# A change to a kernel

A Trainium2 kernel in raw Bass. Each change is traced through the code before it is run; then its result is given, and at the end why.

## The inputs

From the reference program:

~~~python
kernel_name = 'mk_prb_d1_jaxref_r4_58ec1c'
~~~

The reference program's inputs, by name, type and shape:

~~~text
L0_attn_inputs_q: float32 [16, 512, 256]
L0_attn_Wq: float32 [256, 256]
L0_attn_bq: float32 [256]
L0_attn_Wk: float32 [256, 256]
L0_attn_bk: float32 [256]
L0_attn_Wv: float32 [256, 256]
L0_attn_bv: float32 [256]
L0_attn_Wo: float32 [256, 256]
L0_attn_bo: float32 [256]
L0_ffn_w_in: float32 [1024, 256]
L0_ffn_w_out: float32 [256, 512]
L0_ffn_w1: float32 [1024, 256]
L0_ffn_w2: float32 [8, 256, 512]
L0_ffn_wg: float32 [2, 256]
L0_ffn_we: float32 [8, 256]
L0_ffn_gb: float32 [2]
L0_ffn_eb: float32 [8]
~~~

## The kernel

This version passes the check below. Parts that the changes do not touch are left out, as marked.

~~~python
import numpy as np
import concourse.bass as bass
from concourse import mybir
from contextlib import ExitStack
def layer_program(nc, x, w_k, w_v, w_q, w_o, w_in, w_out, w_exp, w_rt, b_q, b_kl, b_vo,
                  c_stay, c_round, out):
    f32, f32r, bf16, i32 = mybir.dt.float32, mybir.dt.float32r, mybir.dt.bfloat16, mybir.dt.int32
    ALU = mybir.AluOpType
    ACT = mybir.ActivationFunctionType
    AX = mybir.AxisListType.X
    P = 128
    B, S, D = 16, 512, 256
    N = B * S
    TB = S // P
    DC = D // P
    HC = 4
    E = 8
# ... lines 18 to 22 left out
    NT = NH * TB
# ... lines 24 to 29 left out
    H1 = 512
    W1 = 2 * 1024
    UNIT = E * HC * D // B
    KS = 7
# ... lines 34 to 39 stand in the diff
            return ctx.enter_context(nc.sbuf_tensor(name, shape, dt))
        def sem(name):
            return ctx.enter_context(nc.semaphore(name))
        def pair(name, shape):
            return sb(name + "_hi", shape, f32r), sb(name + "_lo", shape, f32r)
        KL = D + 10
        wkv_hi, wkv_lo = pair("wkv", [P, DC, KL + D])
        wq_hi, wq_lo = pair("wq", [P, DC, D])
        win_hi, win_lo = pair("win", [P, DC, 1024])
        wout_hi, wout_lo = pair("wout", [P, HC, D])
        wexp_hi, wexp_lo = pair("wexp", [P, W1 + B * UNIT])
        wo = sb("wo", [P, DC, D], f32)
        wstage = sb("wstage", [P, 1024], f32)
        xt = sb("xt", [P, TB, D], f32)
        res = sb("res", [P, TB, D], f32)
        xn = xt
        xnT_hi, xnT_lo = pair("xnT", [P, DC, S])
        kb = sb("kb", [P, TB, D], f32)
        expt = sb("expt", [P, 2, 512], f32)
        relut = sb("relut", [P, 2, 512], f32)
        phik = sb("phik", [P, TB, D], f32)
        v = sb("v", [P, TB, DC, P + 1], f32)
        qn = kb[:, :, :].rearrange("p t n -> p (t n)").rearrange("p (c s) -> p c s", c=DC)
        phiq = sb("phiq", [P, DC, S], f32)
        qn_hi, qn_lo = pair("qn", [P, DC, S])
        gated = sb("gated", [P, 2, S], f32)
        h_hi, h_lo = pair("h", [P, HC, S])
        m_hi, m_lo = pair("m", [P, DC, D])
        NROW = 16 + 4 * NSLOT
        stay = sb("stay", [P, 2 * P + DC * 32 + NROW + 11], f32)
        ident = stay[:, 0:P]
# ... lines 71 to 84 left out
        bvo = sb("bvo", [P, 2 * D], f32)
        bv, bo = bvo[:, 0:D].rearrange("p (c n) -> p c n", c=DC), bvo[:, D:2 * D]
# ... lines 87 to 93 left out
        kvm = relut[:, 0, 0:DC * P].rearrange("p (c n) -> p c n", c=DC)
        kvT = relut[:, 1, 0:DC * P].rearrange("p (c n) -> p c n", c=DC)
# ... lines 96 to 116 left out
        fill = wexp_hi[:, W1 + B * UNIT - 4 * CAP // P:].bitcast(i32).rearrange("p (n w) -> p n w", w=4)
# ... lines 118 to 124 left out
        ends = wstage[0:1, 4 * NT:4 * NT + NSLOT].bitcast(i32)
        zeros = wstage[:, 512:1024]
        tab = wstage[:, 0:4 * NT].bitcast(i32).rearrange("p (n w) -> p n w", w=4)
        cur = sb("cur", [P, 2, TB, 4], i32)
# ... lines 129 to 134 stand in the diff
        rh_hi = [xnT_hi[:, n, :].rearrange("p (j k) -> p j k", j=HC) for n in range(2)] + [h_hi[:, n, :].rearrange("p (j k) -> p j k", j=HC) for n in range(2)]
        rh_lo = [xnT_lo[:, n, :].rearrange("p (j k) -> p j k", j=HC) for n in range(2)] + [h_lo[:, n, :].rearrange("p (j k) -> p j k", j=HC) for n in range(2)]
        ring = [res[:, t, :] for t in range(TB)] + [relut[:, t // 2, (t % 2) * D:(t % 2 + 1) * D] for t in range(TB)]
        pair_mask = crow[:, 0:16]
# ... lines 139 to 148 left out
        bank = [ctx.enter_context(nc.psum_tensor(f"bank{i}", [P, 512], f32)) for i in range(8)]
# ... lines 150 to 169 left out
        t_done = sem("t_done")
# ... lines 171 to 173 left out
        hid_done = sem("hid_done")
        rh_done = sem("rh_done")
        acc_done = sem("acc_done")
        rt_done = sem("rt_done")
        nb_done = sem("nb_done")
        m_done = sem("m_done")
        y_done = sem("y_done")
        info_done = sem("info_done")
        thi = sem("thi")
# ... lines 183 to 187 left out
        sil_rdy = sem("sil_rdy")
        rsil_rdy = sem("rsil_rdy")
        hhi_rdy = sem("hhi_rdy")
        qhi_rdy = sem("qhi_rdy")
# ... lines 192 to 197 stand in the diff
        phiq_rdy = sem("phiq_rdy")
        lg_rdy = sem("lg_rdy")
        oh_rdy = sem("oh_rdy")
        gate_rdy = sem("gate_rdy")
        rg_rdy = sem("rg_rdy")
        kvm_rdy = sem("kvm_rdy")
# ... lines 204 to 207 left out
        qn_rdy = sem("qn_rdy")
        qlo_rdy = sem("qlo_rdy")
        mlo_rdy = sem("mlo_rdy")
        base_rdy = sem("base_rdy")
# ... lines 212 to 220 left out
        res_rdy = sem("res_rdy")
        hlo_rdy = sem("hlo_rdy")
        row_st = sem("row_st")
        hs_st = sem("hs_st")
# ... lines 225 to 236 left out
        def wait(e, s, n):
            if not isinstance(n, int) or n > 0:
                e.wait_ge(s, n)
        def wait_apart(e, s, n):
            wait(e, s, n)
            if not isinstance(n, int):
                e.sem_inc(passed, 1)
# ... lines 244 to 246 left out
        def first_row(b):
            return isinstance(b, int) and b == 0
# ... lines 249 to 257 left out
        stage_kv = [
            (by_chunk(flat(kb)[:, 0:DC * D], D), w_k, wkv_hi[:, :, 0:D], wkv_lo[:, :, 0:D]),
            (wrt_f, w_rt, wkv_hi[:, :, D:KL], wkv_lo[:, :, D:KL]),
            (by_chunk(flat(kb)[:, DC * D:2 * DC * D], D), w_v, wkv_hi[:, :, KL:KL + D], wkv_lo[:, :, KL:KL + D]),
        ]
        stage_q = [(by_chunk(expt[:, 0, :], D), w_q, wq_hi[:, :, :], wq_lo[:, :, :])]
        stage_in = [
            (flat(res), w_in[:, 0, :], win_hi[:, 0, :], win_lo[:, 0, :]),
            (flat(phiq), w_in[:, 1, :], win_hi[:, 1, :], win_lo[:, 1, :]),
# ... lines 267 to 270 left out
        stage_out = [(by_chunk(wstage[:, :], D), w_out, wout_hi[:, :, :], wout_lo[:, :, :])]
        def out_rows(b):
            return out[bass.ds(b * S, S), :].rearrange("(t p) d -> p t d", p=P)
# ... lines 274 to 279 left out
        def pieces(e, at, t, first):
            for i in range(first, first + 2):
                e.dma_start(hb[t][32 * i:32 * i + 32, :].rearrange("p (b f) -> p b f", b=TB),
                            h_d[bass.ds(at, P), i * P:(i + 1) * P].rearrange("(b p) f -> p b f", b=TB)).then_inc(h_ld[t], 16)
        @block.sync
        def _(sp):
            sp.dma_start(xt[:, :, :], x[0, :, :].rearrange("(t p) d -> p t d", p=P)).then_inc(x_ld, 16)
            def loads(done, pairs, stage):
                for to, of in [(buf, of) for buf, of, _, _ in stage] + pairs:
                    sp.dma_start(to, of).then_inc(done, 16)
# ... lines 290 to 293 left out
            loads(out_w_ld, [(bvo[:, :], b_vo), (wo[:, :, :], w_o)], [])
            sp.wait_ge(fill_set, 2)
            for c in range(NCLS):
                sp.dma_start(tab_d[c * CAP:(c + 1) * CAP, :].rearrange("(p n) w -> p n w", p=P), fill[:, :, :]).then_inc(fill_st, 16)
# ... lines 298 to 304 stand in the diff
                else:
                    wait_apart(sp, base_rdy, DC * b)
                    sp.dma_start(out_rows(b - 1), res[:, :, :]).then_inc(base_st, 16)
                    wait_apart(sp, base_st, 16 * b)
                sp.dma_start(res[:, :, :], x_rows(b)).then_inc(r_ld, 16)
                if first_row(b):
                    sp.wait_ge(w1_split, 1)
                    loads(out_w_ld, [], stage_out)
                    sp.wait_ge(ffn_split, 3)
# ... lines 314 to 319 stand in the diff
            for n in range(NCLS + 1):
                if n < NCLS:
                    g, k = divmod(n, NCLS // 2)
                    j, i = PAIRS[k]
                    end = sp.value_load(ends[0:1, 16 * g + 4 * j + i:16 * g + 4 * j + i + 1], min_val=0, max_val=SENT)
# ... lines 325 to 327 left out
                sp.dma_start(h_d[tail, :], zeros).then_inc(zero_st, 16)
            sp.wait_ge(wexp_split, B)
            sp.wait_ge(infoi_rdy, 1)
            sp.wait_ge(zero_st, 16 * (NCLS + 1))
# ... lines 332 to 338 stand in the diff
                for t in range(TB):
                    at = rows_at[t]
                    if first_row(q) and t == 2:
                        sp.wait_ge(qlo_rdy, DC * B)
                    wait_apart(sp, tr_done, TB * q + t - 3)
                    pieces(sp, at, t, 0)
                    sp.dma_start(tab[:, bass.ds(q * TB + t, 1), :].rearrange("p t w -> p (t w)"),
                                 tab_d[bass.ds(at, P), :]).then_inc(tab_ld, 16)
            tiles_in(0)
            sp.wait_ge(base_rdy, DC * B)
            sp.dma_start(out_rows(B - 1), res[:, :, :]).then_inc(base_st, 16)
            with sp.Fori(1, NH) as q:
# ... lines 351 to 361 stand in the diff
            def hidden(j, banks):
                for half in range(2):
                    lo = half * 512 + j * P
                    for c in range(DC):
                        mm = mm3(pe, bank[banks[half]][:, :], win_hi[:, c, lo:lo + P], win_lo[:, c, lo:lo + P],
                                 xnT_hi[:, c, :], xnT_lo[:, c, :], c == 0, c == DC - 1)
                mm.then_inc(hid_done, 1)
            def routed(t, banks):
                for half in range(2):
                    for c in range(DC):
                        mm = mm3(pe, bank[banks[half]][:, :], xnT_hi[:, c, t * P:(t + 1) * P], xnT_lo[:, c, t * P:(t + 1) * P],
                                 w1_hi[:, c, half * H1:(half + 1) * H1], w1_lo[:, c, half * H1:(half + 1) * H1], c == 0, c == DC - 1)
                mm.then_inc(rh_done, 1)
            def batch(b, last):
                for t in range(TB):
                    if t == 0:
                        wait(pe, rg_rdy, TB * b)
                    x_hi, x_lo = xnT_hi[:, :, t * P:(t + 1) * P], xnT_lo[:, :, t * P:(t + 1) * P]
                    for c in range(DC):
                        if t == 0:
                            pe.wait_ge(tlo, DC * b + c + 1)
                        mm = mm3(pe, bank[t][:, 0:KL], x_hi[:, c, :], x_lo[:, c, :],
                                 wkv_hi[:, c, 0:KL], wkv_lo[:, c, 0:KL], c == 0, c == DC - 1)
                    mm.then_inc(k_done, 1)
                    if t == 2:
                        pe.wait_ge(kb_rdy, TB * b + 1)
                    for c in range(DC):
                        mm = mm3(pe, bank[7 if t < 2 else 0][:, (t % 2) * D:(t % 2 + 1) * D], x_hi[:, c, :], x_lo[:, c, :],
                                 wkv_hi[:, c, KL:KL + D], wkv_lo[:, c, KL:KL + D], t % 2 == 0 and c == 0, c == DC - 1, True)
                    if t % 2 == 1:
                        mm.then_inc(v_done, 1)
                if first_row(b):
                    pe.wait_ge(w_split, 2)
                for o in range(DC):
                    if o == 1:
                        wait(pe, base_rdy, DC * b - 1)
                    for c in range(DC):
                        mm = mm3(pe, bank[4 + o][:, :], wq_hi[:, c, o * P:(o + 1) * P], wq_lo[:, c, o * P:(o + 1) * P],
                                 xnT_hi[:, c, :], xnT_lo[:, c, :], c == 0, c == DC - 1)
                    mm.then_inc(q_done, 1)
                if first_row(b):
                    pe.wait_ge(ffn_split, 2)
                    pe.wait_ge(const_set, 1)
                wait(pe, base_rdy, DC * b)
# ... lines 406 to 409 left out
                for c in range(DC):
                    for t in range(TB):
                        mm = pe.matmul(bank[2][:, c * (P + 1):(c + 1) * (P + 1)], phik[:, t, c * P:(c + 1) * P], v[:, t, c, :],
                                       start=(c == 0 and t == 0), stop=(t == TB - 1), skip_group_check=True)
                mm.then_inc(acc_done, 1)
# ... lines 415 to 420 left out
                W = NSLOT
                pe.matmul(bank[5][:, 256:256 + TB * W], triones[:, 0, :], oh[:, :, :].rearrange("p t c -> p (t c)"),
                          start=True, stop=False, skip_group_check=True)
                for n in range(TB, 0, -1):
                    o = 256 + (TB + 1 - n) * W
                    mm = pe.matmul(bank[5][:, o:o + n * W], triones[:, 1, :], oh[:, 0:n, :].rearrange("p t c -> p (t c)"),
                                   start=False, stop=(n == 1), skip_group_check=True)
                mm.then_inc(rt_done, 1)
                pe.wait_ge(phiq_rdy, DC * (b + 1))
                pe.wait_ge(kstep, KS * b + 2)
                pe.wait_ge(gate_rdy, HC * b + 1)
                for c in range(DC):
                    for t in range(TB):
                        mm = pe.matmul(bank[6][32 * t:32 * t + 32, 0:P], khead[:, c, :], phiq[:, c, t * P:(t + 1) * P],
                                       start=(c == 0), stop=(c == DC - 1))
                mm.then_inc(nb_done, 1)
                pe.wait_ge(gate_rdy, HC * b + 2)
# ... lines 438 to 440 left out
                if first_row(b):
                    pe.wait_ge(out_w_ld, 16 * 3)
                pe.wait_ge(kvT_rdy, b + 1)
                for c in range(DC):
                    mm = pe.matmul(bank[4][:, c * D:(c + 1) * D], kvT[:, c, :], wo[:, c, :], start=True, stop=True)
                mm.then_inc(m_done, 1)
# ... lines 447 to 449 left out
                for c in range(DC):
                    mm = pe.matmul(bank[(6, 2)[c]][:, :], spread[:, c, :], qn_hi[:, 1, :], start=True, stop=True)
                    mm.then_inc(nb_done, 1)
                pe.wait_ge(rg_rdy, TB * b + 3)
                hidden(2, (3, 7))
                if last:
                    pe.wait_ge(info_rdy, 1)
                    pe.wait_ge(rank_rd, B)
                    for n in range(3):
                        mm = pe.matmul(bank[5][0:1, n * NT:(n + 1) * NT], info[0:NT, n:n + 1], ident[0:NT, 0:NT],
                                       start=True, stop=True)
# ... lines 461 to 470 stand in the diff
                if first_row(b):
                    pe.wait_ge(ffn_split, 3)
                if last:
                    pe.wait_ge(infoi_rdy, 1)
                for js in ((0, 1), (2,)):
                    pe.wait_ge(hlo_rdy, HC * b + js[-1] + 1)
                    for t in range(TB):
# ... lines 478 to 483 stand in the diff
                    for c in range(DC):
                        mm3(pe, y(t), qn_hi[:, c, t * P:(t + 1) * P], qn_lo[:, c, t * P:(t + 1) * P],
                            m_hi[:, c, :], m_lo[:, c, :], False, False, True)
                    mm = mm3(pe, y(t), h_hi[:, 3, t * P:(t + 1) * P], h_lo[:, 3, t * P:(t + 1) * P],
                             wout_hi[:, 3, :], wout_lo[:, 3, :], False, True, True)
# ... lines 489 to 495 stand in the diff
            pe.wait_ge(infoi_rdy, 1)
            pe.wait_ge(rsil_rdy, TB * B)
            pe.wait_ge(rg_rdy, TB * B)
            expert_regs = [nc.alloc_registers(f"expert{n}", [mybir.EngineType.PE]) for n in range(2 * GT)]
            def experts_in(q, half):
                nc.regs_load(expert_regs[2 * TB * half:2 * TB * (half + 1)],
                             experts_i[:, bass.ds(q * TB, TB), :].rearrange("p t n -> p (t n)"))
            def group(g, last):
                tiles = LAST_TILES if last else GT
                for t in range(tiles):
                    at = [nc.snap(r, [mybir.EngineType.PE], min_val=0, max_val=(E - 1) * HC * D)
                          for r in expert_regs[2 * t:2 * t + 2]]
                    wait(pe, ysum, GT * g + t - 7)
                    if first_row(g) and t in (5, 6):
                        pe.wait_ge(base_rdy, DC * B - 6 + t)
                    pe.wait_ge(tlo2, GT * g + t + 1)
                    for n in range(2):
                        for j in range(HC):
                            off = at[n] + (W1 + j * D)
                            mm = mm3(pe, bank[t][:, n * D:(n + 1) * D], rh_hi[t % TB][:, j, :], rh_lo[t % TB][:, j, :],
                                     wexp_hi[:, bass.ds(off, D)], wexp_lo[:, bass.ds(off, D)],
                                     n == 0 and j == 0, j == HC - 1, True)
                        if n == 0 and t % TB == 0 and not last:
                            experts_in(2 * g + t // TB + 1, 1 - t // TB)
                    mm.then_inc(sw_done, 1)
            experts_in(0, 0)
            rounds(pe, group, NG)
        @block.scalar
        def _(act):
# ... lines 525 to 536 stand in the diff
                act.activation(gated[:, j % 2, :], bank[gate_bank][:, :], ACT.Silu).then_inc(sil_rdy, 1)
            def high(b, j):
                act.wait_ge(gate_rdy, HC * b + j + 1)
                act.copy(h_hi[:, j, :], gated[:, j % 2, :]).then_inc(hhi_rdy, 1)
            def routed_silu(b, t, gate_bank):
                act.wait_ge(rh_done, TB * b + t + 1)
                act.activation(hs[t], bank[gate_bank][:, :], ACT.Silu).then_inc(rsil_rdy, 1)
            def batch(b, last):
                if first_row(b):
                    act.wait_ge(w_split, 2)
                    act.wait_ge(const_set, 1)
                for i in range(2):
                    act.wait_ge(v_done, 2 * b + i + 1)
                    wait(act, acc_done, b)
                    act.copy(v[:, 2 * i:2 * i + 2, :, 0:P],
                             bank[7 if i == 0 else 0][:, :].rearrange("p (t c n) -> p t c n", t=2, c=DC)).then_inc(v_rdy, 1)
                    act.wait_ge(kb_rdy, TB * b + 2 * i + 2)
                    wait(act, hs_st, 16 * TB * b)
# ... lines 555 to 560 left out
                for o in range(DC):
                    act.wait_ge(q_done, DC * b + o + 1)
                    act.wait_ge(phik_rdy, 2 * b + o + 1)
                    act.activation(expt[:, o, :], bank[4 + o][:, :], ACT.Relu, bias=nbq[:, o:o + 1], scale=-1.0).then_inc(neg_rdy, 1)
                    act.activation(relut[:, o, :], bank[4 + o][:, :], ACT.Relu, bias=bq[:, o:o + 1])
                    act.wait_ge(neg_rdy, 4 * b + o + 3)
                    act.activation(expt[:, o, :], expt[:, o, :], ACT.Exp, scale=-1.0).then_inc(eq_rdy, 1)
                wait(act, y_done, DC * b)
                if first_row(b):
# ... lines 570 to 580 left out
                act.copy(m_hi[:, :, :].rearrange("p c n -> p (c n)"), bank[4][:, :]).then_inc(mhi_rdy, 1)
                routed_silu(b, 3, 0)
                for c in range(DC):
                    act.wait_ge(qn_rdy, DC * b + c + 1)
                    act.copy(qn_hi[:, c, :], qn[:, c, :]).then_inc(qhi_rdy, 1)
# ... lines 586 to 588 left out
                high(b, 3)
                if not last:
                    t_high(b + 1)
            act.wait_ge(kv_w_ld, 16 * 4)
# ... lines 593 to 599 stand in the diff
            high_parts(stage_w1[:1])
            rounds(act, batch, B)
            def high_tile(t, g):
                act.wait_ge(tr_done, GT * g + t + 1)
                wait(act, sw_done, GT * g + t - 3)
                act.copy(rh_hi[t % TB], hT[t % 2]).then_inc(thi2, 1)
            def group(g, last):
                tiles = LAST_TILES if last else GT
                if not last:
                    rows_at = rows_of(mybir.EngineType.Activation, g * GT + TB, GT)
                for t in range(tiles):
                    if not first_row(g) or t > 0:
                        if first_row(g) and t == 2:
                            act.wait_ge(y_done, DC * B)
                        high_tile(t, g)
                    if not last:
                        pieces(act, rows_at[t], t % TB, 2)
# ... lines 617 to 623 stand in the diff
            act.wait_ge(hid_done, HC * B)
            act.wait_ge(rh_done, TB * B)
            high_tile(0, 0)
            act.wait_ge(qlo_rdy, DC * B)
# ... lines 628 to 631 left out
        def _(dve):
# ... lines 633 to 641 left out
            def norm(b):
                dve.wait_ge(x_ld, 16 * (b + 1))
                for t in range(TB):
                    ins = dve.bn_stats(stats[:, t, :], xt[:, t, :])
                link(ins)
                if not isinstance(b, int):
                    dve.sem_inc(passed, 1)
                for t in range(TB):
                    ins = dve.bn_aggr(mv[:, t, :], stats[:, t, :])
                link(ins)
                dve.tensor_scalar(var[:, :], mv[:, :, 1], EPS_LN, None, ALU.add).then_inc(var_rdy, 1)
            def normalise(b):
                dve.wait_ge(rstd_rdy, b + 1)
# ... lines 655 to 664 stand in the diff
                link(dve.tensor_reduce(lmax[:, :, 1:3], lg[:, :, 2:10].rearrange("p t (g e) -> p t g e", g=2), AX, ALU.max))
                dve.tensor_tensor(lg[:, :, 0:2], lg[:, :, 0:2], lmax[:, :, 0:1].broadcast_to([P, TB, 2]), ALU.subtract)
                l8 = lg[:, :, 2:10].rearrange("p t (g e) -> p t g e", g=2)
                dve.tensor_tensor(l8, l8, lmax[:, :, 1:3].unsqueeze(3).broadcast_to([P, TB, 2, 4]), ALU.subtract).then_inc(lg_rdy, 1)
            wj = w4[:, :, :].unsqueeze(3).broadcast_to([P, TB, 4, 4])
            wi = w4[:, :, :].unsqueeze(2).broadcast_to([P, TB, 4, 4])
            def probabilities(b):
                dve.wait_ge(ex_rdy, b + 1)
                dve.tensor_tensor(gsum[:, :], ex[:, :, 0], ex[:, :, 1], ALU.add)
                link(dve.tensor_tensor(gg[:, :, 1], ex[:, :, 1], ex[:, :, 0], ALU.is_gt))
                link(dve.tensor_scalar(gg[:, :, 0], gg[:, :, 1], -1.0, 1.0, ALU.mult, ALU.add))
                g4 = gg[:, :, :].unsqueeze(3).broadcast_to([P, TB, 2, 4])
                link(dve.tensor_tensor(exs[:, :, :, :], ex[:, :, 2:10].rearrange("p t (g e) -> p t g e", g=2), g4, ALU.mult))
                link(dve.tensor_tensor(w4[:, :, :], exs[:, :, 0, :], exs[:, :, 1, :], ALU.add))
                link(dve.tensor_reduce(esum[:, :], w4[:, :, :], AX, ALU.add))
# ... lines 680 to 682 left out
            def best_two(b):
# ... lines 684 to 687 left out
                link(dve.tensor_tensor(cmp[:, :, :, :], cmp[:, :, :, :], cmq[:, :, :, :], ALU.add))
                link(dve.tensor_reduce(win[:, :, :], cmp[:, :, :, :], AX, ALU.add))
# ... lines 690 to 697 left out
            rank_bank = bank[5][:, 256:256 + 5 * NSLOT].rearrange("p (t c) -> p t c", c=NSLOT)
            def ranks_in(b):
                dve.wait_ge(rt_done, b + 1)
                dve.tensor_tensor(rank[:, :, :], rank_bank, run[:, :].unsqueeze(1).broadcast_to([P, TB + 1, NSLOT]),
                                  ALU.add).then_inc(rank_rd, 1)
            def table_rows(b):
                wait(dve, row_st, 16 * TB * b)
                wait(dve, hs_st, 16 * TB * b)
# ... lines 706 to 711 left out
                link(dve.tensor_reduce(wts[:, :, 1], q, AX, ALU.add))
                dve.tensor_reduce(pos[:, :], rank[:, 0:TB, :], AX, ALU.add)
# ... lines 714 to 717 left out
                link(dve.tensor_reduce(wts[:, :, 2], q, AX, ALU.add))
                dve.tensor_scalar(tok[:, :], tok[:, :], float(S), None, ALU.add).then_inc(row_rdy, 1)
            def gate(b, j, up_bank):
                dve.wait_ge(sil_rdy, HC * b + j + 1)
                dve.tensor_tensor(gated[:, j % 2, :], gated[:, j % 2, :], bank[up_bank][:, :], ALU.mult).then_inc(gate_rdy, 1)
            def routed_gate(b, t, up_bank):
                dve.wait_ge(rsil_rdy, TB * b + t + 1)
                dve.tensor_tensor(hs[t], hs[t], bank[up_bank][:, :], ALU.mult).then_inc(rg_rdy, 1)
            def batch(b, last):
                start(LN_LINKS + PER * b)
                def k_in(t):
                    dve.wait_ge(k_done, TB * b + t + 1)
                    dve.tensor_tensor(kb[:, t, :], bank[t][:, 0:D], bk, ALU.add)
                    dve.tensor_tensor(lg[:, t, :], bank[t][:, D:KL], brt, ALU.add).then_inc(kb_rdy, 1)
                def phi_k(i):
                    dve.wait_ge(ek_rdy, 2 * b + i + 1)
                    wait(dve, acc_done, b)
                    wait(dve, hs_st, 16 * TB * b)
# ... lines 736 to 743 stand in the diff
                probabilities(b)
                wait(dve, rt_done, b)
                best_two(b)
                if first_row(b):
                    dve.wait_ge(ffn_split, 2)
                for o in range(DC):
                    dve.wait_ge(eq_rdy, DC * b + o + 1)
                    wait(dve, nb_done, 3 * (b - 1) + 1)
                    dve.tensor_tensor(phiq[:, o, :], expt[:, o, :], relut[:, o, :], ALU.add).then_inc(phiq_rdy, 1)
                acc = bank[2][:, 0:DC * (P + 1)].rearrange("p (c n) -> p c n", c=DC)
                if first_row(b):
# ... lines 755 to 762 left out
                for c in range(DC):
                    ins = dve.scalar_tensor_tensor(kvm[:, c, :], bv[:, c, :], ksum[:, c:c + 1], acc[:, c, 0:P],
                                                   ALU.mult, ALU.add)
                ins.then_inc(kstep, 1)
                dve.wait_ge(kstep, KS * b + 3)
# ... lines 768 to 781 stand in the diff
                dve.wait_ge(kstep, KS * b + 4)
                dve.reciprocal(rn, rn).then_inc(kstep, 1)
                dve.wait_ge(kstep, KS * b + 5)
                dve.tensor_copy(rhigh.bitcast(f32r), rn).then_inc(kstep, 1)
                dve.wait_ge(kstep, KS * b + 6)
                dve.scalar_tensor_tensor(rn, rhigh, low_row, rn, ALU.mult, ALU.add).then_inc(kstep, 1)
                dve.wait_ge(kstep, KS * b + 7)
                dve.tensor_tensor(rdiag, rn.unsqueeze(1).broadcast_to([P, TB, P]),
# ... lines 790 to 797 stand in the diff
                dve.tensor_tensor(m_lo[:, :, :].rearrange(mflat), bank[4][:, :], m_hi[:, :, :].rearrange(mflat).bitcast(f32),
                                  ALU.subtract).then_inc(mlo_rdy, 1)
                routed_gate(b, 3, 1)
# ... lines 801 to 808 stand in the diff
                    dve.tensor_tensor(qn_lo[:, c, :], qn[:, c, :], qn_hi[:, c, :].bitcast(f32), ALU.subtract).then_inc(qlo_rdy, 1)
                if last:
# ... lines 811 to 829 stand in the diff
                def step(ins):
                    ins.then_inc(t_link, 1)
                    steps[0] += 1
                    dve.wait_ge(t_link, steps[0])
                step(dve.scalar_tensor_tensor(cnt_i[:, :], run[:, :], float(P - 1), slot_row, ALU.add, ALU.subtract))
# ... lines 835 to 838 left out
                while k < NSLOT:
                    step(dve.tensor_tensor(sums[:, 1 - a, NSLOT:], sums[:, a, NSLOT:],
                                           sums[:, a, NSLOT - k:2 * NSLOT - k], ALU.add))
# ... lines 842 to 847 left out
                step(dve.scalar_tensor_tensor(memt[:, 2, :], first, -float(P), slot_rel, ALU.mult, ALU.add))
                step(dve.scalar_tensor_tensor(memt[:, 2, :], memt[:, 2, :], part128, memb[:, :], ALU.add, ALU.mult))
                step(dve.tensor_reduce(info[:, 0:3], memt, AX, ALU.add))
                dve.tensor_scalar(info[:, 2:3], info[:, 2:3], float(SENT), None, ALU.add).then_inc(info_rdy, 1)
            def low_parts(stage, n):
                for buf, _, hi, lo in stage:
                    n += 1
                    dve.wait_ge(w_round, n)
                    ins = dve.tensor_tensor(lo, buf, hi.bitcast(f32), ALU.subtract)
                ins.then_inc(w_split, 1)
            def transposed(t, g):
                dve.wait_ge(h_ld[t % TB], 64 * (2 * g + t // TB + 1))
                wait(dve, tlo2, GT * g + t - 1)
                dve.transpose(hT[t % 2].rearrange("p j (b k) -> p b j k", b=TB),
                              hb[t % TB].rearrange("p (b j k) -> p b j k", b=TB, j=HC)).then_inc(tr_done, 1)
            def low(t, g):
                dve.wait_ge(thi2, GT * g + t + 1)
                dve.tensor_tensor(rh_lo[t % TB], hT[t % 2], rh_hi[t % TB].bitcast(f32), ALU.subtract).then_inc(tlo2, 1)
            dve.memset(triones[:, 1, :], 1.0)
            dve.memset(v[:, :, :, P:P + 1], 1.0)
            start(0)
# ... lines 869 to 875 stand in the diff
            dve.tensor_scalar(nbq[:, :], bq[:, :], -1.0, None, ALU.mult)
            dve.tensor_copy(triones[:, 0, :], tri_f)
            dve.tensor_copy(spread[:, :, :], spread_f)
# ... lines 879 to 882 left out
            rounds(dve, batch, B)
            def add(t, g, n):
                wts = cur[:, t // TB, t % TB, :].bitcast(f32)
                if n == 0:
                    dve.tensor_scalar(ring[t], bank[t][:, 0:D], wts[:, 1:2], None, ALU.mult).then_inc(ystep, 1)
                else:
                    dve.scalar_tensor_tensor(ring[t], bank[t][:, D:2 * D], wts[:, 2:3], ring[t],
                                             ALU.mult, ALU.add).then_inc(ysum, 1)
            def ahead(step, t, g, last):
                if not last or t < LAST_TILES:
# ... lines 893 to 896 left out
            def group(g, last):
                tiles = LAST_TILES if last else GT
                for t in range(tiles):
                    wait(dve, out_st[t], 16 * g)
                    dve.wait_ge(cur_rdy, 2 * g + t // TB + 1)
                    dve.wait_ge(sw_done, GT * g + t + 1)
                    add(t, g, 0)
                    ahead(low, t + 3, g, last)
                    dve.wait_ge(ystep, GT * g + t + 1)
                    add(t, g, 1)
                    ahead(transposed, t + 4, g, last)
# ... lines 908 to 910 left out
            dve.wait_ge(base_st, 16 * B)
            dve.wait_ge(m_done, B)
            rounds(dve, group, NG)
        @block.gpsimd
        def _(pool):
# ... lines 916 to 920 left out
            def reciprocal_root(b):
                pool.wait_ge(var_rdy, b + 1)
                pool.tensor_tensor(rstd[:, :], var[:, :], mhalf[:, :], ALU.pow).then_inc(rstd_rdy, 1)
            def low(j, n, hhi, hlo):
                pool.wait_ge(hhi, n + 1)
                for half in range(2):
                    cols = slice(half * 256, half * 256 + 256)
                    ins = pool.tensor_tensor(h_lo[:, j, cols], gated[:, j % 2, cols], h_hi[:, j, cols].bitcast(f32), ALU.subtract)
                ins.then_inc(hlo, 1)
            def split(n, to, cols):
                wait_apart(pool, w_ld, 16 * (n + 1))
                half = cols // 2
                for k in range(2):
                    ins = pool.tensor_copy(wexp_hi[:, bass.ds(to + k * half, half)], wstage[:, k * half:(k + 1) * half])
                ins.then_inc(g_link, 1)
                pool.wait_ge(g_link, n + 1)
                for k in range(2):
                    ins = pool.tensor_tensor(wexp_lo[:, bass.ds(to + k * half, half)], wstage[:, k * half:(k + 1) * half],
                                             wexp_hi[:, bass.ds(to + k * half, half)].bitcast(f32), ALU.subtract)
                ins.then_inc(wexp_split, 1)
# ... lines 941 to 946 stand in the diff
                ins.then_inc(res_rdy, 1)
                split(b, b * UNIT + W1, UNIT)
                if last:
                    pool.wait_ge(wexp_split, B)
                    pool.memset(zeros, 0.0).then_inc(zero_set, 1)
                low(0, HC * b, hhi_rdy, hlo_rdy)
                low(1, HC * b + 1, hhi_rdy, hlo_rdy)
                if first_row(b):
                    pool.wait_ge(fill_st, 16 * (NCLS + 1))
# ... lines 956 to 963 stand in the diff
                low(2, HC * b + 2, hhi_rdy, hlo_rdy)
                low(3, HC * b + 3, hhi_rdy, hlo_rdy)
            reciprocal_root(0)
            def cut_in(of, n):
                return [of[:, k * 256:(k + 1) * 256] for k in range(n)]
            def low_part(buf, hi, lo, done):
                for b_, h_, l_ in zip(cut_in(buf, 4), cut_in(hi, 4), cut_in(lo, 4)):
                    ins = pool.tensor_tensor(l_, b_, h_.bitcast(f32), ALU.subtract)
# ... lines 972 to 990 left out
            rounds(pool, batch, B)
            def entries(g, half):
                wait_apart(pool, tab_ld, 16 * TB * (2 * g + half + 1))
                for t in range(TB):
                    wait_apart(pool, out_st[TB * half + t], 16 * g)
                pool.tensor_copy(cur[:, half, :, :], tab[:, bass.ds((2 * g + half) * TB, TB), :]).then_inc(cur_rdy, 1)
                wait_apart(pool, cur_rdy, 2 * g + half + 1)
                pool.tensor_copy(idx_cur[:, half, :], cur[:, half, :, 0]).then_inc(idxc_rdy, 1)
            def scatter(g, t):
# ... lines 1000 to 1002 left out
                pool.indirect_dma_start(out, bass.IndirectOffsetOnAxis(ap=idx_cur[:, t // TB, t % TB:t % TB + 1], axis=0), ring[t], None,
                                        bounds_check=N - 1, oob_is_err=False, compute_op=ALU.add).then_inc(out_st[t], 16)
            def group(g, last):
                for t in range(LAST_TILES if last else GT):
                    scatter(g, t)
                    if not last and t == 1:
                        entries(g, 1)
                    if not last and t == 5:
                        entries(g + 1, 0)
            entries(0, 0)
            pool.wait_ge(base_st, 16 * B)
# ... lines 1014 to 1016 left out
def constants():
    P, D, N = 128, 256, 8192
    p = np.arange(P)
    ident = np.eye(P, dtype=np.float32)
    tri = (p[:, None] < p[None, :]).astype(np.float32)
    head = (p[:, None] // 16 == p[None, :] // 16).astype(np.float32)
    f = (np.arange(2)[None, :, None] * P + p[:, None, None]) // 16
    heads = (f == np.arange(16)[None, None, :]).astype(np.float32)
    heads = np.concatenate([heads, heads], 2)
    spread = np.ascontiguousarray(np.tile(heads.transpose(2, 1, 0), (4, 1, 1)))
    pairs = [(g, j, i) for g in range(2) for j in range(4) for i in range(4) if j < i]
    mask = np.zeros((4, 4), np.float32)
    row, ea, eb = (np.zeros(32, np.float32) for _ in range(3))
    for n, (g, j, i) in enumerate(pairs):
        mask[j, i] = 1
        slot = 16 * g + 4 * j + i
        row[slot], ea[slot], eb[slot] = n * (N + P), (4 * g + j) * 4 * D, (4 * g + i) * 4 * D
    crow = np.concatenate([mask.ravel(), row, ea, eb, row - 12 * (N + P)])
    crow = np.broadcast_to(crow, (P, crow.size))
    part = np.stack([p * P, p] + [t * P + p for t in range(4)] + [-(p // 16 % 2)] + [p // 32 == t for t in range(4)], 1)
    stay = np.concatenate([ident, head, heads.reshape(P, -1), crow, part], 1)
    other = np.concatenate([tri, spread.reshape(P, -1)], 1)
    return {"c_stay": stay.astype(np.float32), "c_round": other.astype(np.float32)}
def kernel(**inputs):
    import concourse.bacc as bacc
    from concourse.bass_utils import run_bass_kernel_spmd
    a = {k: np.asarray(v) for k, v in inputs.items()}
# ... lines 1044 to 1064 stand in the diff
        **constants(),
    }
    arrays = {k: np.ascontiguousarray(v) for k, v in arrays.items()}
    nc = bacc.Bacc("TRN2", target_bir_lowering=False, num_devices=1)
    args = [nc.dram_tensor(k, v.shape, mybir.dt.from_np(v.dtype), kind="ExternalInput").ap() for k, v in arrays.items()]
    args.append(nc.dram_tensor("out", (8192, 256), mybir.dt.float32, kind="ExternalOutput").ap())
    layer_program(nc, *args)
    got = run_bass_kernel_spmd(nc, [arrays], core_ids=[0]).results[0]["out"]
    return got.reshape(16, 512, 256)
~~~

## The check

Each version is built for the chip and then run in the instruction-level simulator with its race detector on. The run must end, and the outputs must be finite and agree with the reference within bounds. A version can fail by a data race, a semaphore race, a deadlock, NaN or inf, wrong values, a read of memory that it has not written, or a refusal by the build. The simulator fills memory that was never written with NaN and refuses most reads of bytes that still belong to an earlier tile. The race detector takes semaphore waits and drains, with what follows from them, as order. Queue order serves between TensorE's matmuls and transposes, except in the row-tile case below; on another engine it does not order a compute instruction's write after an earlier compute instruction's read, whatever the distance. It also counts as data races, when nothing orders them, two engines on one PSUM bank and 32-partition quadrant, reads included; two matmuls from different row tiles of one tiling mode into one bank and quadrant; and two Pool instructions in which different Q7 cores both read or both write the same 16 partitions, the cores being counted from each operand's start partition. A wait on an engine's compute instruction covers its earlier compute instructions. Most reads of SBUF or PSUM bytes last written under another tensor's name are refused, padding included.

## Change 1, to the kernel above

~~~diff
--- before.py
+++ after.py
@@ -34,6 +34,7 @@
     EPS_LN, EPS_N = 1e-5, 1e-6
     h_d = nc.dram_tensor("h_d", (ROWS, H1), f32, kind="Internal").ap()
     tab_d = nc.dram_tensor("tab_d", (ROWS, 4), i32, kind="Internal").ap()
+    xn_d = nc.dram_tensor("xn_d", (S, D), f32, kind="Internal").ap()
     ctx = ExitStack()
     with ctx:
         def sb(name, shape, dt):
@@ -129,6 +130,8 @@
         idx_cur = sb("idx_cur", [P, 2, TB], i32)
         hs = [phik[:, 0:2, :].rearrange("p t d -> p (t d)"), phik[:, 2:4, :].rearrange("p t d -> p (t d)"),
               expt[:, 0, :], expt[:, 1, :]]
+        xn_blocks = xt[:, :, :].rearrange("p t d -> p (t d)").rearrange("p (b c k) -> p b c k", c=DC, k=32)
+        xT = phik[:, :, :].rearrange("p t d -> p (t d)").rearrange("p (c s) -> p c s", c=DC)
         hb = [xt[:, 0:2, :].rearrange("p t d -> p (t d)"), xt[:, 2:4, :].rearrange("p t d -> p (t d)"),
               kb[:, 0:2, :].rearrange("p t d -> p (t d)"), kb[:, 2:4, :].rearrange("p t d -> p (t d)")]
         hT = [phiq[:, n, :].rearrange("p (j k) -> p j k", j=HC) for n in range(2)]
@@ -192,6 +195,9 @@
         mhi_rdy = sem("mhi_rdy")
         kvT_rdy = sem("kvT_rdy")
         xn_rdy = sem("xn_rdy")
+        xn_st = sem("xn_st")
+        xn_ld = sem("xn_ld")
+        xT_rdy = sem("xT_rdy")
         tlo = sem("tlo")
         kb_rdy = sem("kb_rdy")
         phik_rdy = sem("phik_rdy")
@@ -298,7 +304,10 @@
             sp.dma_start(tab_d[SENT:ROWS, :], fill[:, 0, :]).then_inc(fill_st, 16)
             def load(b, last):
                 if not last:
-                    sp.wait_ge(t_done, DC * (b + 1))
+                    if first_row(b):
+                        sp.wait_ge(t_done, DC)
+                    else:
+                        wait_apart(sp, xT_rdy, 2 * b)
                     sp.dma_start(xt[:, :, :], x_rows(b + 1)).then_inc(x_ld, 16)
                 if first_row(b):
                     sp.wait_ge(ffn_split, 1)
@@ -314,6 +323,13 @@
                 else:
                     sp.wait_ge(wexp_split, b)
                 sp.dma_start(wstage[:, 0:UNIT], w_exp[:, bass.ds(b * UNIT + W1, UNIT)]).then_inc(w_ld, 16)
+                if not last:
+                    wait_apart(sp, xn_rdy, b + 2)
+                    sp.dma_start(xn_d.rearrange("(t p) d -> p t d", p=P), xn[:, :, :]).then_inc(xn_st, 16)
+                    wait_apart(sp, xn_st, 16 * (b + 1))
+                    for i in range(4):
+                        sp.dma_start(xt[32 * i:32 * i + 32, :, :].rearrange("p t d -> p (t d)").rearrange("p (b f) -> p b f", f=D // 4),
+                                     xn_d[:, i * (D // 4):(i + 1) * (D // 4)].rearrange("(b p) f -> p b f", p=32)).then_inc(xn_ld, 16)
             rounds(sp, load, B)
             sp.wait_ge(zero_set, 1)
             sp.wait_ge(ends_rdy, 1)
@@ -332,7 +348,7 @@
             sp.wait_ge(fill_st, 16 * (NCLS + 1))
             sp.wait_ge(row_st, 16 * TB * B)
             sp.wait_ge(hs_st, 16 * TB * B)
-            sp.wait_ge(t_done, DC * B)
+            sp.wait_ge(xT_rdy, 2 * (B - 1))
             def tiles_in(q):
                 wait_apart(sp, tab_ld, 16 * TB * q)
                 rows_at = rows_of(mybir.EngineType.SP, q * TB, TB)
@@ -351,11 +367,13 @@
                 tiles_in(q)
         @block.tensor
         def _(pe):
-            def transposes(b):
-                pe.wait_ge(xn_rdy, b + 1)
+            def first_transposes():
+                pe.wait_ge(xn_rdy, 1)
                 for c in range(DC):
                     for t in range(TB):
-                        mm = pe.transpose(bank[2 + 2 * c][:, t * P:(t + 1) * P], xn[:, t, c * P:(c + 1) * P], ident)
+                        for i in range(4):
+                            at = i * (D // 4) + c * 32
+                            mm = pe.matmul(bank[2 + 2 * c][32 * i:32 * i + 32, t * P:(t + 1) * P], xn[:, t, at:at + 32], ident, start=True, stop=True)
                     mm.then_inc(t_done, 1)
             w1_hi = wexp_hi[:, 0:W1].rearrange("p (c n) -> p c n", c=DC)
             w1_lo = wexp_lo[:, 0:W1].rearrange("p (c n) -> p c n", c=DC)
@@ -461,10 +479,7 @@
                     mm.then_inc(info_done, 1)
                 pe.wait_ge(rg_rdy, TB * (b + 1))
                 hidden(3, (0, 1))
-                pe.wait_ge(mlo_rdy, b + 1)
                 pe.wait_ge(qn_rdy, DC * (b + 1))
-                if not last:
-                    transposes(b + 1)
                 def y(t):
                     return bank[5 + t // 2][:, (t % 2) * D:(t % 2 + 1) * D]
                 pe.wait_ge(rank_rd, b + 1)
@@ -478,6 +493,7 @@
                         for j in js:
                             mm3(pe, y(t), h_hi[:, j, t * P:(t + 1) * P], h_lo[:, j, t * P:(t + 1) * P],
                                 wout_hi[:, j, :], wout_lo[:, j, :], t % 2 == 0 and j == 0, False, True)
+                pe.wait_ge(mlo_rdy, b + 1)
                 pe.wait_ge(qlo_rdy, DC * (b + 1))
                 pe.wait_ge(hlo_rdy, HC * (b + 1))
                 for t in range(TB):
@@ -489,7 +505,7 @@
                     if t % 2 == 1:
                         mm.then_inc(y_done, 1)
             pe.wait_ge(kv_w_ld, 16 * 4)
-            transposes(0)
+            first_transposes()
             pe.wait_ge(w_split, 1)
             rounds(pe, batch, B)
             pe.wait_ge(wexp_split, B)
@@ -525,12 +541,16 @@
             def high_parts(stage):
                 for buf, _, hi, _ in stage:
                     act.copy(hi, buf).then_inc(w_round, 1)
+            def first_high():
+                for c in range(DC):
+                    act.wait_ge(t_done, c + 1)
+                    act.copy(xnT_hi[:, c, :], bank[2 + 2 * c][:, :]).then_inc(thi, 1)
             def t_high(b):
-                for c in range(DC):
-                    act.wait_ge(t_done, DC * b + c + 1)
-                    wait(act, hid_done, HC * b)
-                    wait(act, rh_done, TB * b)
-                    act.copy(xnT_hi[:, c, :], bank[2 + 2 * c][:, :]).then_inc(thi, 1)
+                act.wait_ge(xT_rdy, 2 * b)
+                act.wait_ge(hid_done, HC * b)
+                act.wait_ge(rh_done, TB * b)
+                for c in range(DC):
+                    act.copy(xnT_hi[:, c, :], xT[:, c, :]).then_inc(thi, 1)
             def silu(b, j, gate_bank):
                 act.wait_ge(hid_done, HC * b + j + 1)
                 wait(act, hlo_rdy, HC * b + j - 1)
@@ -593,7 +613,7 @@
             high_parts(stage_kv)
             act.wait_ge(q_w_ld, 16 * 4)
             high_parts(stage_q)
-            t_high(0)
+            first_high()
             act.wait_ge(in_w_ld, 16 * 2)
             high_parts(stage_in)
             act.wait_ge(w1_ld, 16 * 2)
@@ -617,7 +637,7 @@
             act.wait_ge(infoi_rdy, 1)
             act.wait_ge(zero_st, 16 * (NCLS + 1))
             act.wait_ge(hs_st, 16 * TB * B)
-            act.wait_ge(t_done, DC * B)
+            act.wait_ge(xT_rdy, 2 * (B - 1))
             rows_at = rows_of(mybir.EngineType.Activation, 0, TB)
             for t in range(2):
                 pieces(act, rows_at[t], t, 2)
@@ -655,10 +675,26 @@
                 for t in range(TB):
                     ins = dve.tensor_scalar(xn[:, t, :], xt[:, t, :], mv[:, t, 0:1], rstd[:, t:t + 1], ALU.subtract, ALU.mult)
                 ins.then_inc(xn_rdy, 1)
+            def first_low():
+                for c in range(DC):
+                    dve.wait_ge(thi, c + 1)
+                    dve.tensor_tensor(xnT_lo[:, c, :], bank[2 + 2 * c][:, :], xnT_hi[:, c, :].bitcast(f32), ALU.subtract).then_inc(tlo, 1)
+            def x_transposed(b, half):
+                if half == 0:
+                    dve.wait_ge(xn_ld, 64 * b)
+                    dve.wait_ge(hs_st, 16 * TB * b)
+                dve.transpose(xT[:, :, half * 256:half * 256 + 256].rearrange("p c (b k) -> p b c k", k=32),
+                              xn_blocks[:, 8 * half:8 * half + 8, :, :]).then_inc(xT_rdy, 1)
             def t_low(b):
                 for c in range(DC):
                     dve.wait_ge(thi, DC * b + c + 1)
-                    dve.tensor_tensor(xnT_lo[:, c, :], bank[2 + 2 * c][:, :], xnT_hi[:, c, :].bitcast(f32), ALU.subtract).then_inc(tlo, 1)
+                    dve.tensor_tensor(xnT_lo[:, c, :], xT[:, c, :], xnT_hi[:, c, :].bitcast(f32), ALU.subtract).then_inc(tlo, 1)
+            def base(b):
+                dve.wait_ge(res_rdy, b + 1)
+                for n in range(2):
+                    dve.wait_ge(y_done, DC * b + n + 1)
+                    two = res[:, 2 * n:2 * n + 2, :].rearrange("p t d -> p (t d)")
+                    dve.tensor_tensor(two, two, bank[5 + n][:, :], ALU.add).then_inc(base_rdy, 1)
             def logits_in(b):
                 dve.wait_ge(kb_rdy, TB * (b + 1))
                 link(dve.tensor_tensor(lmax[:, :, 0], lg[:, :, 0], lg[:, :, 1], ALU.max))
@@ -736,8 +772,14 @@
                     dve.scalar_tensor_tensor(phik[:, 2 * i:2 * i + 2, :].rearrange("p t n -> p (t n)"),
                                              kb[:, 2 * i:2 * i + 2, :].rearrange("p t n -> p (t n)"), 0.0,
                                              expt[:, i, :], ALU.max, ALU.add).then_inc(phik_rdy, 1)
+                if not first_row(b):
+                    if not last:
+                        norm(b + 1)
+                    base(b - 1)
                 for t in range(TB):
                     k_in(t)
+                    if t == 1 and not first_row(b) and not last:
+                        normalise(b + 1)
                 phi_k(0)
                 logits_in(b)
                 phi_k(1)
@@ -768,14 +810,16 @@
                 dve.tensor_tensor(kvm[:, :, :], kvm[:, :, :], head.unsqueeze(1).broadcast_to([P, DC, P]),
                                   ALU.mult).then_inc(kvm_rdy, 1)
                 gate(b, 1, 1)
-                dve.wait_ge(kvm_rdy, b + 1)
-                dve.transpose(kvT.rearrange("p c n -> p (c n)"), kvm.rearrange("p c n -> p (c n)")).then_inc(kvT_rdy, 1)
                 ranks_in(b)
                 if last:
                     dve.wait_ge(wexp_split, B)
                     dve.wait_ge(rank_rd, B)
                     dve.tensor_copy(ends, rank[0:1, TB, :]).then_inc(ends_rdy, 1)
                 table_rows(b)
+                dve.wait_ge(kvm_rdy, b + 1)
+                dve.transpose(kvT.rearrange("p c n -> p (c n)"), kvm.rearrange("p c n -> p (c n)")).then_inc(kvT_rdy, 1)
+                if first_row(b):
+                    norm(1)
                 routed_gate(b, 1, 1)
                 dve.wait_ge(nb_done, 3 * b + 1)
                 dve.tensor_scalar(rn, bank[6][:, 0:P], EPS_N, None, ALU.max).then_inc(kstep, 1)
@@ -790,8 +834,8 @@
                                   own_block.unsqueeze(2).broadcast_to([P, TB, P]), ALU.mult).then_inc(rn_rdy, 1)
                 if last:
                     tile_list()
-                else:
-                    norm(b + 1)
+                if first_row(b):
+                    normalise(1)
                 routed_gate(b, 2, 7)
                 dve.wait_ge(mhi_rdy, b + 1)
                 mflat = "p c n -> p (c n)"
@@ -801,8 +845,6 @@
                 for c in range(DC):
                     dve.wait_ge(nb_done, 3 * b + 2 + c)
                     dve.tensor_tensor(qn[:, c, :], phiq[:, c, :], bank[(6, 2)[c]][:, :], ALU.mult).then_inc(qn_rdy, 1)
-                if not last:
-                    normalise(b + 1)
                 gate(b, 2, 7)
                 for c in range(DC):
                     dve.wait_ge(qhi_rdy, DC * b + c + 1)
@@ -811,19 +853,18 @@
                     dve.wait_ge(info_done, 1)
                     dve.tensor_copy(experts_i.rearrange("p t n -> p n t"), bank[5][0:1, 0:2 * NT].rearrange("p (n t) -> p n t", n=2))
                     dve.tensor_copy(at_i, bank[5][0:1, 2 * NT:3 * NT]).then_inc(infoi_rdy, 1)
+                if not last:
+                    x_transposed(b + 1, 0)
                 gate(b, 3, 1)
                 if not last:
+                    x_transposed(b + 1, 1)
                     t_low(b + 1)
                 if last:
                     for t in range(2):
                         transposed(t, 0)
                     for t in range(2):
                         low(t, 0)
-                dve.wait_ge(res_rdy, b + 1)
-                for n in range(2):
-                    dve.wait_ge(y_done, DC * b + n + 1)
-                    two = res[:, 2 * n:2 * n + 2, :].rearrange("p t d -> p (t d)")
-                    dve.tensor_tensor(two, two, bank[5 + n][:, :], ALU.add).then_inc(base_rdy, 1)
+                    base(b)
             def tile_list():
                 dve.wait_ge(v_link, LN_LINKS + PER * (B - 1) + RT_LINKS)
                 steps = [0]
@@ -869,7 +910,7 @@
             norm(0)
             normalise(0)
             low_parts(stage_kv, 0)
-            t_low(0)
+            first_low()
             low_parts(stage_q, len(stage_kv))
             dve.wait_ge(q_w_ld, 16 * 4)
             dve.wait_ge(kv_w_ld, 16 * 4)
@@ -941,6 +982,8 @@
             def batch(b, last):
                 def scatter(d, src, t, done):
                     pool.indirect_dma_start(d, bass.IndirectOffsetOnAxis(ap=pos_i[:, t:t + 1], axis=0), src, None).then_inc(done, 16)
+                if not first_row(b) and not last:
+                    reciprocal_root(b + 1)
                 pool.wait_ge(r_ld, 16 * (b + 1))
                 for t in range(TB):
                     ins = pool.tensor_tensor(res[:, t, :], res[:, t, :], bo, ALU.add)
@@ -956,8 +999,8 @@
                 wait_apart(pool, row_rdy, b + 1)
                 for t in range(TB):
                     scatter(tab_d, rows[:, t, :], t, row_st)
-                if not last:
-                    reciprocal_root(b + 1)
+                if first_row(b):
+                    reciprocal_root(1)
                 for t in range(TB):
                     wait_apart(pool, rg_rdy, TB * b + t + 1)
                     scatter(h_d, hs[t], t, hs_st)
@@ -1044,21 +1087,23 @@
     def chunks(w):
         k, n = w.shape
         return np.ascontiguousarray(w.reshape(k // 128, 128, n).transpose(1, 0, 2))
+    def blocks(w):
+        return np.ascontiguousarray(w.reshape(4, 2, 32, -1).transpose(0, 2, 1, 3).reshape(128, 2, -1))
     def every(b):
         return np.ascontiguousarray(np.broadcast_to(b, (128, b.size)))
     w1 = a["L0_ffn_w1"].reshape(2, 4, 4, 32, 256).transpose(0, 2, 1, 3, 4).reshape(1024, 256)
-    w1 = chunks(w1.T).reshape(128, -1)
+    w1 = blocks(w1.T).reshape(128, -1)
     w2 = np.ascontiguousarray(a["L0_ffn_w2"].transpose(0, 2, 1).reshape(8, 4, 128, 256).transpose(2, 0, 1, 3)).reshape(128, -1)
     arrays = {
         "x": a["L0_attn_inputs_q"],
-        "w_k": chunks(a["L0_attn_Wk"]),
-        "w_v": chunks(a["L0_attn_Wv"]),
-        "w_q": chunks(a["L0_attn_Wq"]),
+        "w_k": blocks(a["L0_attn_Wk"]),
+        "w_v": blocks(a["L0_attn_Wv"]),
+        "w_q": blocks(a["L0_attn_Wq"]),
         "w_o": chunks(a["L0_attn_Wo"]),
-        "w_in": chunks(a["L0_ffn_w_in"].T),
+        "w_in": blocks(a["L0_ffn_w_in"].T),
         "w_out": chunks(a["L0_ffn_w_out"].T),
         "w_exp": np.concatenate([w1, w2], 1),
-        "w_rt": chunks(np.concatenate([a["L0_ffn_wg"], a["L0_ffn_we"]], 0).T),
+        "w_rt": blocks(np.concatenate([a["L0_ffn_wg"], a["L0_ffn_we"]], 0).T),
         "b_q": np.ascontiguousarray(a["L0_attn_bq"].reshape(2, 128).T),
         "b_kl": every(np.concatenate([a["L0_attn_bk"], a["L0_ffn_gb"], a["L0_ffn_eb"]])),
         "b_vo": every(np.concatenate([a["L0_attn_bv"], a["L0_attn_bo"]])),
~~~

### Trace

1. Hunks in order.
 - New DRAM `xn_d` (512, 256). New views `xn_blocks` (over `xt`) and `xT` (over `phik`). New semaphores `xn_st`, `xn_ld`, `xT_rdy`.
 - SP: `load` waits `xT_rdy` in place of `t_done`. It then stores xn to `xn_d` and reads it back into `xt` in four DMAs. The tail wait becomes `xT_rdy`.
 - PE: `first_transposes` serves batch 0 only, as 32-column matmuls into banks 2 and 4. Later transposes go, and the `mlo_rdy` wait moves down.
 - ACT: `first_high`, `t_high` from `xT`, and the tail wait.
 - DVE: `first_low`, `x_transposed`, `t_low` from `xT`, `base`. `norm`/`normalise`/`base` shift, and the `kvT` transpose comes after `table_rows`.
 - Pool: `reciprocal_root(b + 1)` moves to the batch start for b ≥ 1.
 - Host: `blocks` replaces `chunks` for the weights contracted with xnT.

2. Does the feature order agree everywhere? `blocks` puts row 64i+32c+r at partition 32i+r, chunk c. `first_transposes` takes `at = i * (D // 4) + c * 32` and writes partitions 32i..32i+31, so partition 32i+r holds feature 64i+32c+r. The read-back gives partition 32i+p, block b, column f = xn[32b+p, 64i+f]. `xn_blocks` splits f into (c, k), and each 32x32 transpose puts feature 64i+32c+k at partition 32i+k, token 32b+p. The same order holds. w_k, w_v, w_q, w_in, w_rt and w1 all use `blocks`; w_o and w_out contract other operands and stay.

3. Are the new operands legal? Transpose input is [128, 8, 2, 32] and the output view of `xT[:, :, half*256:...]` has the same shape, the form `transposed` uses. Each half covers 8·32 = 256 tokens. The DMA sides are [32, 16, 64] each, with partitions in dim 0. Each matmul has K = 128, M = 32, N = 128 and writes at partition 32i. Output columns are distinct, each is a single start/stop, and different column tiles may share a bank on disjoint partitions under the Trainium skill's PSUM page. SBUF gains nothing.

4. Semaphore values. Round 0: x_ld reaches 32 after `t_done` 2. DVE `norm(1)` waits 32, `normalise(1)` makes xn_rdy 2, and SP waits b+2 = 2. Then xn_st is 16, xn_ld 64, and `x_transposed(1, ·)` waits 64·1 and hs_st 64, making xT_rdy 2. Round 7: SP waits xT_rdy 14, loads x(8), x_ld is 144, and `norm(8)` waits 16·9 = 144. xn_rdy 9 is awaited, xn_st 128, xn_ld 512, xT_rdy 16. Round 15 does none; the tail waits 2·15 = 30, which is the total. The four read-backs share one semaphore, but the wait is for their full sum, and the next four come after `xT_rdy`.

5. Can `xt` or `xn_d` be overwritten early? The read-back follows a full `xn_st`, so the store has read `xt`. The next x load follows `xT_rdy` 2b, after both transposes. The next store to `xn_d` is behind that wait too, and the transposes waited for every `xn_ld`. For b = 0 the PE reads end with `sp.wait_ge(t_done, DC)`. Later `hb` loads on SP and ACT wait for `xT_rdy` 30.

6. `xT` lies on `phik`, which holds hs[0] and hs[1]. Could the transpose overwrite rows still being scattered? `dve.wait_ge(hs_st, 16 * TB * b)` with argument b+1 requires all four scatters of batch b. The next writer of these bytes is `phi_k` in batch b+1. It waits for `ek_rdy`, an ACT increment following t_high's reads. DVE's own t_low reads raise `tlo`; PE waits it before k_done, `k_in` waits k_done, and ACT's exponentials follow `kb_rdy`. The exact ACT exponential lines are left out, but `act.wait_ge(kb_rdy, TB * b + 2 * i + 2)` is printed just before them.

7. xnT overwrites: `t_high` waits hid_done 4(b+1) and rh_done 4(b+1) for its argument, so PE has read all of batch b. t_low follows `thi`. PE's next k matmul waits `tlo`.

8. Removed PE waits. `mlo_rdy` stood before the transposes into bank 4. What now falls between is hidden(3) on banks 0 and 1 and y on banks 5 and 6. m_hi/m_lo are read only after the moved wait. `qn_rdy` stays, which frees banks 6 and 2. Bank 4 is next written in the following q stage, after `mlo_rdy`. Banks 3, 7 and 0 are released by `tlo`, since t_low follows gate(b, 2) and gate(b, 3).

9. `base(b - 1)` now reads banks 5 and 6 in batch b. PE meanwhile writes banks 0–3 and 7. Bank 5 is held by `wait(pe, base_rdy, DC * b - 1)` and bank 6 by `wait(pe, base_rdy, DC * b)`. The last batch runs base(14) at its start and base(15) at its end, giving 32 = DC·B, as SP and PE expect.

10. Deadlock? At b ≥ 1, DVE's norm(b+1) needs x_ld, which SP issues first in load(b); load(b-1) ends on xn_rdy b+1, produced earlier. base(b-1) needs res_rdy b from the preceding Pool batch. Then k_in(0), k_in(1) and normalise(b+1) follow; Pool's reciprocal_root(b+1) is first in its batch, after low(3) of b-1, which needs only finished gates. x_transposed(b+1, 0) precedes gate(b, 3). Pool's hs scatters precede low(2), so they need neither gate 2 nor gate 3. ACT's t_high comes after high(b, 3), for which gate 3 is issued before half 1. In batch 0 SP also needs ffn_split 3; the increment is on left-out lines, and PE already needed it before y.

11. Link counters and reused statistics. norm still contributes its two links in each non-last batch, so per-batch totals stay; the last batch reaches tile_list without it. For b ≥ 1 mv and var are rewritten by norm(b+1) only after x_ld, which follows xT_rdy, hence xn_st, xn_rdy and normalise(b); for norm(1) x_ld follows t_done, hence xn_rdy and normalise(0). Pool's rstd write follows var_rdy, which lies after those reads.

12. `kvT` moved past `table_rows`: kvm must survive longer. kvm_rdy is still awaited and kvT_rdy still precedes PE's m. The scratch used by `table_rows` is on left-out lines, so whether it aliases relut cannot be told; no printed line writes relut there.

13. Weighing: layout, counts and orders all close. The riskiest new access is the transpose into `phik` over rows being scattered, closed by `dve.wait_ge(hs_st, 16 * TB * b)`. The residual risk is the unseen table_rows scratch. The forecast is that the version should pass.

Verdict before the run: it passes the check (chance of passing: 81 in 100).

### Result

The version passed the check. It also gave the right result on a Trainium2 chip.

## Why change 1 passed

A near version failed with a data race:

~~~text
PsumBankConflict: PSUM bank conflict (core 0): PE WRITE(bank6) and the earlier DVE READ(bank6) both use PSUM bank 6, partitions 0-31, and nothing orders them: the earlier instruction is DVE instruction #105 and engine PE is only synchronized with DVE instructions through #104.
Prior Instruction I-4126 : DVE TensorTensor wait:S[nb_done]>=2 out=[dt.float32@kb_set:[[1024, 128], [1, 512]]] in=[dt.float32@phiq_set:[[1024, 128], [1, 512]], dt.float32@bank6_set:[[512, 128], [1, 512]]] op=AluOpType.mult  update:S[qn_rdy]++1
[cut]
~~~

From that version to this one:

~~~diff
--- before.py
+++ after.py
@@ -480,4 +480,5 @@
                 pe.wait_ge(rg_rdy, TB * (b + 1))
                 hidden(3, (0, 1))
+                pe.wait_ge(qn_rdy, DC * (b + 1))
                 def y(t):
                     return bank[5 + t // 2][:, (t % 2) * D:(t % 2 + 1) * D]
~~~

The easiest place to break is on PE just before the y sums. The change removes `transposes(b + 1)` there and moves `pe.wait_ge(mlo_rdy, b + 1)` below the first y matmuls, but `pe.wait_ge(qn_rdy, DC * (b + 1))` stays. y(2) and y(3) write bank 6, which DVE reads in `dve.tensor_tensor(qn[:, c, :], phiq[:, c, :], bank[(6, 2)[c]][:, :], ALU.mult).then_inc(qn_rdy, 1)` for c = 0.

The near version lacks only that wait. Its message names a DVE multiply with `wait:S[nb_done]>=2` and `S[qn_rdy]++1`: batch 0, c = 0, instruction #105. PE was synchronized only through #104, likely `routed_gate(b, 3, 1)`, printed just before the qn loop and covered by `pe.wait_ge(rg_rdy, TB * (b + 1))`. The first y group waits for hlo_rdy up to j = 1, whose gate comes earlier still on DVE. The PE write is likely y(2) in that group; the message gives only its bank and partitions.

The message supplies the deciding rule: two engines on one bank and the same partitions need an order. The Trainium skill's PSUM page calls such an overlap a hardware error. The near version on a chip: not run. The passing version also gave the right result on a chip.

The trace in hindsight. The forecast was right. Step 8 decided the place the near version exposes: "`qn_rdy` stays, which frees banks 6 and 2". Step 13 ranked the transpose into `phik` as riskier instead; its hs_st wait does close that.

Step 9 is false in "PE meanwhile writes banks 0–3 and 7". The matmuls after `pe.wait_ge(kb_rdy, TB * b + 1)` at t == 2 need `k_in(0)`, which follows `base(b - 1)` on DVE. Until then PE's matmuls of batch b can write banks 0, 1, 2 and 7, not 3. The conclusion is unchanged.

Step 8 is false in counting hidden(3) among what now falls between: `hidden(3, (0, 1))` already stood before the old `mlo_rdy` wait, so only the first y matmuls on banks 5 and 6 newly precede it. Its conclusion also stands.

Steps 6, 10 and 12 rested partly on left-out lines: the ek_rdy increments, the ffn_split increments and the `table_rows` scratch. The pass settles these doubts for the checked run.

To carry over. When a change removes or moves PE waits ahead of matmuls into a reused PSUM bank, find the other engine's last read of that bank and check that a remaining PE wait, before the first new write, covers that very read rather than an instruction before it.
